# A change to a kernel

A Trainium2 kernel in raw Bass. Each change is traced through the code before it is run; then its result is given, and at the end why.

## The inputs

The reference program's inputs, by name, type and shape:

~~~text
x: float32 [2, 1024, 256]
ctx_1024: float32 [2, 64, 256]
L0_attn_W_in: float32 [256, 64]
L0_attn_b_in: float32 [64]
L0_attn_W_gate: float32 [256, 256]
L0_attn_b_gate: float32 [256]
L0_attn_W_out: float32 [256, 256]
L0_attn_b_out: float32 [256]
L0_attn_A: float32 [64, 64]
L0_attn_Bm: float32 [64, 64]
L0_attn_C: float32 [256, 64]
L0_attn_D: float32 [256, 64]
L0_xattn_Wq: float32 [256, 256]
L0_xattn_bq: float32 [256]
L0_xattn_Wk: float32 [256, 256]
L0_xattn_bk: float32 [256]
L0_xattn_Wv: float32 [256, 256]
L0_xattn_bv: float32 [256]
L0_xattn_Wo: float32 [256, 256]
L0_xattn_bo: float32 [256]
L0_ffn_Wr: float32 [256, 8]
L0_ffn_br: float32 [8]
L0_ffn_W_up: float32 [4, 256, 682]
L0_ffn_b_up: float32 [4, 682]
L0_ffn_W_down: float32 [8, 682, 256]
L0_ffn_b_down: float32 [8, 256]
~~~

## The kernel

This version passes the check below. Parts that the changes do not touch are left out, as marked.

~~~python
from contextlib import ExitStack
import concourse.bass as bass
from concourse import mybir
def decoder_block(
    nc, x, ctx, w_in, b_in, w_gate, b_gate, w_out, b_out, a_mat, b_mat, c_mat, d_mat,
    wq, bq, wk, bk, wv, bv, wo, bo, wr, br, w_up, b_up, w_down, b_down, out,
):
    F32, F32R, BF16 = mybir.dt.float32, mybir.dt.float32r, mybir.dt.bfloat16
    F16 = mybir.dt.float16
    I32, U32 = mybir.dt.int32, mybir.dt.uint32
    I16 = mybir.dt.int16
    ALU, ACT, AX = mybir.AluOpType, mybir.ActivationFunctionType, mybir.AxisListType
    B, T, D = x.shape
    P = 128
    KC = D // P
    TOK = B * T
    L = 8
    CH = T // L
    NT = TOK // P
    NB = 4
    BLK = TOK // NB
    TPB = BLK // P
    NS = w_in.shape[1]
# ... lines 24 to 26 left out
    PR = HD // 2
    E = wr.shape[1]
    TOP = TOK // E
    NG = w_up.shape[0]
    GS = E // NG
    F = w_up.shape[2]
    FC = -(-F // P)
    FP = FC * P
    FR = F - (FC - 1) * P
    assert 3 * FR + 2 == P
    RW = D + E
    EPS = 1e-5
    SCALE = DK ** -0.5
    ROUNDS = 15
    HIGH_ROUNDS = 7
    STEP = [2.0 ** (28 - 2 * r) for r in range(ROUNDS)]
    UNIT = [2.0 ** 16 if r < HIGH_ROUNDS else 1.0 for r in range(ROUNDS)]
    KQ = 3 * 32
    FAR = 4096
    PAIR = 2
    PAIRS = E // PAIR
    PR_ROWS = 16 * PAIR
    LAG = {"z1": -5, "mx": 2, "nmt": 6, "sc": 7, "pv": 11, "att": 12, "z2": 13, "x2t": 14, "lg": 15}
    LOW_BY_DVE = 2
# ... lines 51 to 56 stand in the diff
    es = ExitStack()
    with es:
        def dram(name, shape):
            return nc.dram_tensor(name, shape, F32, kind="Internal").ap()
        routed = dram("routed_rows", (TOK, RW))
        summed = dram("summed_rows", (TOK, D))
        top = [16512]
        def place(name, shape, dt, at=None):
            size = 2 if dt in (BF16, F16, I16) else 4
            for s in shape[1:]:
                size *= s
            size = -(-size // 32) * 32
            if at is None:
                at = top[0]
                top[0] += size
            assert at + size <= 229344, (name, at + size)
            t = nc.alloc_sbuf_tensor_at(name, shape, dt, offset=at)
            offset_of[name] = at
            end_of[name] = at + size
            return t
        offset_of, end_of = {}, {}
# ... lines 78 to 114 left out
        stack_sign = place("stack_sign", [P, 2], F32)
        stack_one = place("stack_one", [P, 2], F32)
# ... lines 117 to 122 left out
        b_up_c = place("b_up_c", [P, NG, FC], F32)
# ... lines 124 to 136 left out
        XH = place("XH", [P, NB, KC, BLK], F32R)
        XL = place("XL", [P, NB, KC, BLK], F32R)
        QH = place("QH", [P, 2, KC, BLK], F32R, offset_of["XH"])
        QL = place("QL", [P, 2, KC, BLK], F32R, offset_of["XL"])
        HU = place("HU", [P, TOK], F32)
        NMT = place("NMT", [P, 2, BLK], F32R, offset_of["HU"])
        X2T = place("X2T", [P, TPB, D], F32, end_of["NMT"])
        assert end_of["X2T"] <= end_of["HU"]
        PT1 = place("PT1", [P, PR, BLK], F32)
        X1 = [place(f"X1_{n}", [P, KC, BLK], F32, offset_of["PT1"] + 4096 * n if n < 2 else
                    offset_of["XL"] + 8192 + 4096 * (n - 2)) for n in range(NB)]
        G = place("G", [P, NB, KC, BLK], F32)
# ... lines 149 to 163 left out
        PW = place("PW", [NS, L + 1, NS], F32, offset_of["ATT"])
        PB = place("PB", [NS, 6, NS], F32, end_of["PW"])
# ... lines 166 to 177 left out
        stage = [offset_of["QS"]]
        def staged(name, shape, dt=F32):
            t = place(name, shape, dt, stage[0])
            stage[0] = end_of[name]
            assert stage[0] <= end_of["PT0"]
            return t
        win_s = staged("win_s", [P, KC, P])
        wg_s = staged("wg_s", [P, KC, D])
        wo_s = staged("wo_s", [P, KC, D])
        wk_s = staged("wk_s", [P, KC, D])
        wv_s = staged("wv_s", [P, KC, D])
        ab_s = staged("ab_s", [P, NS])
        mx_s = staged("mx_s", [P, P])
        cd_s = staged("cd_s", [P, KC, P])
        cdt_s = staged("cdt_s", [P, D])
        ctx_s = staged("ctx_s", [P, D])
        ctd_s = staged("ctd_s", [P, KC, B, 2, SE])
        kt_s = staged("kt_s", [P, KC, B * SE])
        kf_s = staged("kf_s", [P, KC, B, 2, SE])
        kh_s = staged("kh_s", [P, KC, B, 2, SE], F32R)
        kl_s = staged("kl_s", [P, KC, B, 2, SE], F32R)
# ... lines 199 to 218 stand in the diff
        Y = place("Y", [P, NT, D], F32)
        ROWS = [place("ROWS0", [P, TOK], F32R, offset_of["WUR"]), place("ROWS1", [P, TOK], F32R)]
        row_id = place("row_id", [P, TOK], I32, offset_of["Y"])
        own_row = place("own_row", [P, 2], F32)
        OUTH = place("OUTH", [P, 2, D], F32R, end_of["ROWS0"])
        OUTL = place("OUTL", [P, 2, D], F32R, end_of["OUTH"])
        BY_PE = 4
        assert end_of["OUTL"] <= end_of["WUR"]
        LAST_GROUPS = ((0, 4), (4, 4), (8, 4), (12, 2), (14, 2))
        LAST_BY_ACT = 3
        top[0] = offset_of["ML"]
        bits = place("bits", [P, 2, P], I32)
        HV = place("HV", [P, P], F32)
        LV = place("LV", [P, P], F32)
        left = place("left", [P, 2, P], F32)
        junk = place("junk", [P, 2, P], BF16)
        junk_a = place("junk_a", [P, P], BF16)
        junk_n = place("junk_n", [P, 3], BF16)
# ... lines 237 to 252 left out
        assert top[0] <= end_of["ML"]
        bank = [es.enter_context(nc.psum_tensor(f"bank{k}", [P, 512], F32)) for k in range(8)]
# ... lines 255 to 262 left out
        def live(g, stage):
            return 0 <= g - LAG[stage] < NT
        def batch_of(g, later):
            t = g - LAG["lg"] - later
            return t // TPB if 0 <= t < NT and t % TPB == TPB - 1 else None
        def block_of(g, stage):
            t = g - LAG.get(stage, 0)
            return t // TPB if 0 <= t < NT and t % TPB == 0 else None
        norm_order = []
        for g in UNITS:
            for which, stage in ((1, "z1"), (2, "z2")):
                if live(g, stage):
                    norm_order.append((which, g - LAG[stage]))
        norm_order += [(3, t) for t in range(NT)]
        norm_at = {what: k for k, what in enumerate(norm_order)}
# ... lines 278 to 287 left out
        for n in range(NB):
            if n + 1 < NB:
# ... lines 290 to 333 left out
        for g in UNITS:
            n = block_of(g, "x1t")
            if n is not None:
                for c in range(KC):
                    product(("x1t", n, c), c)
            if live(g, "z1"):
                product(("z1", g - LAG["z1"]), 6 + g % 2)
# ... lines 341 to 347 left out
            for half in range(2):
                if live(g, "sc"):
                    t = g - LAG["sc"]
                    product(("sc", t // TPB, 2 * (t % TPB) + half), 4 + half)
                if half == 1 and batch_of(g, 0) is not None:
                    product(("lg", batch_of(g, 0)), 2 if batch_of(g, 0) == NB - 1 else 1)
                if half == 1 and batch_of(g, 1) is not None:
                    product(("lgt", batch_of(g, 1)), 4 if batch_of(g, 1) >= NB - 2 else 1)
                if live(g, "mx"):
                    product(("mx", g - LAG["mx"], half), 2 + half)
                if half == 0 and block_of(g, "nmt") is not None:
                    product(("nmt", block_of(g, "nmt")), 0)
                if half == 0 and live(g, "pv"):
                    product(("pv", g - LAG["pv"]), 7)
            for c in range(KC):
                if block_of(g - c, "q") is not None:
                    product(("q", block_of(g - c, "q"), c), Q_BANK)
            if live(g, "att"):
                product(("att", g - LAG["att"]), 0)
            if live(g, "z2"):
                product(("z2", g - LAG["z2"]), 6)
            if live(g, "x2t"):
                product(("x2t", g - LAG["x2t"]), 1)
# ... lines 371 to 379 left out
        FPAIRS = FC // 2
        expert_steps = [("gt", 0)]
        for e in range(E):
            expert_steps.append(("up", e, 0))
            if e:
                expert_steps.append(("dn", e - 1))
            if 0 < e < E - 1:
                expert_steps.append(("gt", e + 1))
            expert_steps.append(("up", e, 1))
            if e == 0:
                expert_steps.append(("gt", 1))
            expert_steps.append(("up", e, 2))
        expert_steps.append(("dn", E - 1))
        UP_BANKS = (0, 1, 2, 7)
        for step in expert_steps:
            if step[0] == "up":
                product(step, UP_BANKS[(step[1] * FPAIRS + step[2]) % len(UP_BANKS)])
            if step == ("gt", 0):
                product("first_rows", 3)
            if step[0] == "gt":
                product(step, 5 + step[1] % 2)
            if step[0] == "dn":
                for h in range(2):
                    product(step + (h,), 3 + h)
        for q in range(NT // 2):
            product(("sum", q), (5, 6, 0, 1, 2, 7)[q % 6])
        def bank_of(name):
            return bank[turn_of[name][0]]
        def wait_filled(eng, name):
            k, u = turn_of[name]
            eng.wait_ge(filled[k], u + 1)
        def wait_moved(eng, name):
            k, u = turn_of[name]
            eng.wait_ge(moved[k], u + 1)
        def wait_up_low(eng, g):
# ... lines 415 to 420 stand in the diff
            return filled[turn_of[name][0]]
        def sem_moved(name):
            return moved[turn_of[name][0]]
        def added(t):
            q, i = divmod(t, 2)
            return Y[:, t, :] if q < BY_PE else bank_of(("sum", q))[:, i * D:(i + 1) * D]
        x_in = [sem(f"x_in{n}") for n in range(NB)]
        ab_in, cd_in, win_in, wg_in, wout_in, wq_in, wo_in = [
            sem(n) for n in ("ab_in", "cd_in", "win_in", "wg_in", "wout_in", "wq_in", "wo_in")]
        b_in_in = sem("b_in_in")
        kv_in, bias1_in, bias2_in = sem("kv_in"), sem("bias1_in"), sem("bias2_in")
        ident_made, pool_consts = sem("ident_made"), sem("pool_consts")
        ones_made = sem("ones_made")
        head_masks, masks_made = sem("head_masks"), sem("masks_made")
        win_zero, mx_made, starts_zero = sem("win_zero"), sem("mx_made"), sem("starts_zero")
        w_hi, w_lo = sem("w_hi"), sem("w_lo")
        xh_made, xb_added = sem("xh_made"), sem("xb_added")
        tw1_made = sem("tw1_made")
# ... lines 439 to 447 left out
        q_hi, qs_in = sem("q_hi"), [sem("qs_in0"), sem("qs_in1")]
        bo_added = sem("bo_added")
# ... lines 450 to 464 left out
        wu_in, wd_in = [sem("wu_in0"), sem("wu_in1")], [sem("wd_in0"), sem("wd_in1")]
        wd_masked, wu_zero, stack_masks = sem("wd_masked"), sem("wu_zero"), sem("stack_masks")
        wu_hi, wu_lo_pool, wu_lo_dve = sem("wu_hi"), sem("wu_lo_pool"), sem("wu_lo_dve")
        wd_hi, wd_lo, wd_lo_dve = sem("wd_hi"), sem("wd_lo"), sem("wd_lo_dve")
# ... lines 469 to 475 left out
        def chain(eng, s):
            count = [0]
            def link(ins):
                count[0] += 1
                ins.then_inc(s, 1)
                eng.wait_ge(s, count[0])
# ... lines 482 to 486 left out
        def _(sp):
            xr = by_tiles(x.rearrange("b t d -> (b t) d"))
            for n in range(NB):
# ... lines 490 to 496 left out
            with nc.allow_non_contiguous_dma(reason="short bias columns"):
# ... lines 498 to 509 left out
            with nc.allow_non_contiguous_dma(reason="short bias columns"):
# ... lines 511 to 515 left out
                full = (FC - 1) * P
                for g in range(NG):
                    sp.dma_start(b_up_c[:, g, 0:FC - 1], b_up[g, 0:full].rearrange("(c p) -> p c", p=P))\
                        .then_inc(bias2_in, 16)
                for k in range(3):
                    sp.dma_start(b_up_c[FR * k:FR * k + FR, :, FC - 1], b_up[:, full:F].rearrange("g p -> p g"))\
# ... lines 522 to 527 left out
            for q in range(PR // KC):
                for k, src in enumerate((kh_s, kl_s, kh_s)):
                    sp.dma_start(KS[32 * k:32 * k + 32].rearrange("p (c q) b n -> p c q (b n)", c=KC)[:, :, q, :].bitcast(F32),
                                 src[32 * q:32 * q + 32].rearrange("p c b h s -> p c (b h s)").bitcast(F32))\
                        .then_inc(ks_in, 16)
            for n in range(NB):
                r = n % 2
                wait_moved(sp, ("q", n, 0))
                wait_moved(sp, ("q", n, 1))
                if n >= 2:
                    wait_filled(sp, ("sc", n - 2, PR - 1))
                else:
                    sp.wait_ge(ks_in, KS_IN)
                    sp.wait_ge(km_made, 4)
                    sp.wait_ge(w_lo, 3)
                for q in range(PR // KC):
                    for k, src in enumerate((QH, QH, QL)):
                        sp.dma_start(QS[32 * k:32 * k + 32, r].rearrange("p (c q) n -> p c q n", c=KC)[:, :, q, :].bitcast(F32),
                                     src[32 * q:32 * q + 32, r].bitcast(F32)).then_inc(qs_in[r], 16)
                wait_moved(sp, ("nmt", n))
                if n >= 2:
                    wait_filled(sp, ("sc", n - 2, PR - 1))
# ... lines 550 to 556 stand in the diff
                    wait_up_low(sp, g - 2)
                wu = w_up[g].rearrange("(c p) f -> p c f", p=P)
                sp.dma_start(WUR[:, g % 2, :, 0:F], wu).then_inc(wu_in[g % 2], 16)
                for k in range(2):
                    sp.dma_start(WUR[:, g % 2, :, F + k * FR:F + k * FR + FR], wu[:, :, F - FR:F])\
                        .then_inc(wu_in[g % 2], 16)
            def load_down(e):
                if e >= 2:
                    sp.wait_ge(wd_hi, e - 1)
                    wait_down_low(sp, e - 2)
                full = (FC - 1) * P
                sp.dma_start(WDR[:, e % 2, 0:FC - 1, :],
                             w_down[e, 0:full, :].rearrange("(c p) n -> p c n", p=P))\
                    .then_inc(wd_in[e % 2], 16)
                for k in range(3):
                    sp.dma_start(WDR[FR * k:FR * k + FR, e % 2, FC - 1, :], w_down[e, full:F, :])\
                        .then_inc(wd_in[e % 2], 16)
                sp.dma_start(WDR[3 * FR:P, e % 2, FC - 1, :], b_down[e:e + 1, :].to_broadcast([2, D]))\
                    .then_inc(wd_in[e % 2], 16)
# ... lines 576 to 608 left out
        def _(pool):
# ... lines 610 to 627 left out
            for j, f in enumerate((-1.0, -1.0, -1.0, -2.0, -1.0, 2.25, 0.0, 0.0)):
# ... lines 629 to 631 left out
            link(pool.memset(low_count[:, 2:3], (P * NT - 2 * TOP + TOP) / 16.0))
# ... lines 633 to 652 left out
            for k, row in enumerate((FR, 2 * FR, 3 * FR, 3 * FR + 1)):
                link(pool.tensor_scalar(edge[:, k:k + 1], row_f[:], row - 0.5, None, ALU.is_gt))
            link(pool.memset(stack_one[:, 1:2], 0.0))
            link(pool.tensor_copy(stack_one[:, 0:1], edge[:, 2:3]))
# ... lines 657 to 659 left out
            link(pool.tensor_scalar(stack_sign[:], stack_low[:], -2.0, 1.0, ALU.mult, ALU.add))
            pool.tensor_tensor(stack_sign[:, 0:1], stack_sign[:, 0:1], edge[:, 2:3], ALU.subtract)\
# ... lines 662 to 664 left out
            for n in range(NB):
# ... lines 666 to 681 left out
            def scale(k, width=1, shifted=True):
                at = slice(k, k + width)
# ... lines 684 to 686 left out
                scaled[0] += 1
                pool.wait_ge(ln_pool, scaled[0])
                if shifted:
                    pool.tensor_scalar(shift[:, k:k + 1], mean_var[:, k, 0:1], rstd[:, k:k + 1], -1.0,
                                       ALU.mult, ALU.mult).then_inc(ln_scale, 1)
            def second_normalise(t):
                k = norm_at[2, t]
                wait_filled(pool, ("x2t", t))
                pool.tensor_scalar(X[:, t, 0:D], X[:, t, 0:D], mean_var[:, k, 0:1], rstd[:, k:k + 1],
                                   ALU.subtract, ALU.mult).then_inc(ln2_out, 1)
            for g in UNITS:
                n = block_of(g, "x1t")
                if live(g, "z1"):
                    scale(norm_at[1, g - LAG["z1"]])
                if n is not None:
                    if n == 0:
                        pool.wait_ge(bias2_in, 16 * (6 + NG))
                    wait_filled(pool, ("x1t", n, KC - 1))
# ... lines 705 to 710 stand in the diff
                    if 0 <= t - SECOND_LATER < NT - SECOND_LAST:
                        second_normalise(t - SECOND_LATER)
# ... lines 713 to 719 stand in the diff
                    .then_inc(wu_lo_pool, 1)
            def down_low(e):
                pool.wait_ge(wd_hi, e + 1)
                if e >= 3:
                    wait_filled(pool, ("dn", e - 3, 1))
                last = WDR[:, e % 2, FC - 1]
                pool.tensor_scalar(last, last, stack_low[:, 1:2], None, ALU.mult).then_inc(wd_masked, 1)
                pool.tensor_tensor(WDL[:, e % 3, 0:FC - 1], WDR[:, e % 2, 0:FC - 1],
                                   WDH[:, e % 3, 0:FC - 1].bitcast(F32), ALU.subtract)
                pool.wait_ge(wd_masked, e + 1)
                pool.tensor_tensor(WDL[:, e % 3, FC - 1], last, WDH[:, e % 3, FC - 1].bitcast(F32), ALU.add)\
                    .then_inc(wd_lo, 1)
            pool.wait_ge(stack_masks, 1)
            pool.iota(row_id[:], pattern=[[1, NT], [NT, P]], base=0, channel_multiplier=0).then_inc(rows_ready, 1)
            up_low(0)
            down_low(0)
            down_low(1)
            pool.wait_ge(routed_out, 16 * B)
# ... lines 738 to 745 left out
            for e in range(E - 1):
                if e:
                    pool.wait_ge(scattered[e - 1], 32)
                for h in range(2):
                    wait_moved(pool, ("dn", e, h))
# ... lines 751 to 753 left out
            for t, count in LAST_GROUPS:
                scale(2 * NT + t, count, shifted=False)
        @block.scalar
        def _(act):
            link = chain(act, act_step)
            with nc.allow_non_contiguous_dma(reason="short bias columns"):
# ... lines 760 to 765 left out
            def whole(w, src, arrived):
                act.wait_ge(arrived, 16)
                act.activation(w[0][:], src[:], ACT.Copy).then_inc(w_hi, 1)
            whole(WIN, win_s, win_in)
            def x_high(n):
                for c in range(KC):
                    wait_filled(act, ("xt", n, c))
                    act.activation(XH[:, n, c], bank_of(("xt", n, c))[:], ACT.Copy).then_inc(xh_made, 1)
            x_high(0)
            for n in range(NB):
                if n + 1 < NB:
# ... lines 777 to 780 left out
                act.activation(HU[NS:P, n * BLK:(n + 1) * BLK], bank_of(("u", n))[NS:P, :], ACT.Identity,
                               bias=b_in_c[NS:P, :]).then_inc(sem_moved(("u", n)), 1)
                m = POWERS[n]
                wait_filled(act, ("tw", m))
                act.activation(TW[:, n + 1, :], bank[5][0:NS, 0:NS], ACT.Copy).then_inc(moved[5], 1)
# ... lines 786 to 788 left out
            def gate_out(g):
                n, c = g // 2, g % 2
                wait_filled(act, ("gate", g))
                act.activation(G[:, n, c], bank_of(("gate", g))[:], ACT.Sigmoid,
                               bias=b_gate_c[:, c:c + 1]).then_inc(sem_moved(("gate", g)), 1)
            for i in range(L):
                if POWER_AT.get(i, 256) < 256:
                    m = POWER_AT[i]
                    wait_filled(act, ("tw", m))
                    act.activation(TW[:, 4 + i, :], bank[5][0:NS, 0:NS], ACT.Copy).then_inc(moved[5], 1)
                if i == 0:
                    act.wait_ge(bias1_in, 16 * 3)
                if i == 1:
                    wait_filled(act, "cd")
                    act.activation(cdt_s[:], bank[0][:, 0:D], ACT.Copy).then_inc(moved[0], 1)
                    wait_filled(act, "ctx")
                    for c in range(KC):
                        got = bank[1][:, c * P:(c + 1) * P].rearrange("p (b s) -> p b s", b=B)
                        last = act.activation(ctd_s[:, c], got.unsqueeze(2).to_broadcast([P, B, 2, SE]), ACT.Copy)
                    last.then_inc(moved[1], 1)
                if i == 4:
                    wait_filled(act, "w1")
                    act.activation(W1[:], bank[3][:, 0:D], ACT.Copy).then_inc(moved[3], 1)
# ... lines 812 to 816 left out
            for k in range(len(LEVELS)):
# ... lines 818 to 820 left out
                if k in KT_AT:
                    c = KT_AT[k]
                    wait_filled(act, ("kt", c))
                    act.activation(kt_s[:, c], bank[c][:, 0:B * SE], ACT.Identity, bias=bk_c[:, c:c + 1])\
                        .then_inc(moved[c], 1)
                if k == 2:
# ... lines 827 to 829 left out
                    for h in range(2):
                        act.activation(kf_s[:, :, :, h, :], got, ACT.Copy, scale=half_mask[:, h:h + 1])\
                            .then_inc(kf_made, 1)
                if k == 3:
                    act.wait_ge(kf_made, 2)
                    act.activation(kh_s[:], kf_s[:], ACT.Copy).then_inc(kh_made, 1)
            gate_out(3)
            def normalise(which, t):
                k = norm_at[which, t]
                act.wait_ge(*((ln_scale, t + 1) if which == 1 else (ln3_shift, t // 4 + 1)))
                r = Y[:, t, :] if which == 3 else X[:, t, 0:D]
                act.activation(r, added(t) if which == 3 else r, ACT.Identity, bias=shift[:, k:k + 1], scale=rstd[:, k:k + 1])\
                    .then_inc(ln1_out if which == 1 else ln3_out, 1)
            def exps(m, j):
                if j == 0 and m == 0:
                    act.wait_ge(ks_in, KS_IN)
                    act.wait_ge(km_made, 4)
                if j == 0 and m == 1:
                    wait_filled(act, ("q", 0, KC - 1))
                    wait_filled(act, ("q", 1, KC - 1))
                if j == 0 and m >= 2:
                    wait_filled(act, ("pv", TPB * (m - 1) - 1))
# ... lines 852 to 857 stand in the diff
            for g in UNITS:
                n = block_of(g, "x1t")
                if n is not None:
                    for c in range(KC):
                        wait_filled(act, ("x1t", n, c))
                        if n >= 2:
                            wait_filled(act, ("gate", 2 * n))
                            wait_filled(act, ("gate", 2 * n + 1))
                        act.activation(X1[n][:, c], bank[c][:], ACT.Copy).then_inc(moved[c], 1)
                if live(g - 1, "z1"):
                    normalise(1, g - 1 - LAG["z1"])
                for q in GATE_UNITS.get(g, ()):
                    gate_out(q)
                for half in range(2):
                    if live(g, "sc"):
                        t = g - LAG["sc"]
                        exps(t // TPB, 2 * (t % TPB) + half)
                    if half == 0 and block_of(g, "nmt") is not None:
# ... lines 876 to 883 left out
                        elif n >= 2:
                            wait_filled(act, ("sc", n - 2, 1))
                        act.activation(QS[KQ:P, n % 2, 0, :], bank[0][0:32, :], ACT.Copy).then_inc(qm_made, 1)
                        act.activation(NMT[0:32, n % 2, :], bank[0][0:32, :], ACT.Copy).then_inc(moved[0], 1)
                        wait_moved(act, ("nmt", n))
                        act.activation(QS[KQ:P, n % 2, 1, :], NMT[0:32, n % 2, :].bitcast(F32), ACT.Copy)\
                            .then_inc(qm_made, 1)
                for c in range(KC):
                    n = block_of(g - c, "q")
                    if n is not None:
                        wait_filled(act, ("q", n, c))
                        if n >= 2:
                            wait_filled(act, ("mx", TPB * (n - 1) - 1, KC - 1))
                            act.wait_ge(qs_in[n % 2], 16 * 3 * 4 * (n // 2))
                        act.activation(QH[:, n % 2, c], bank_of(("q", n, c))[:], ACT.Identity,
                                       bias=bq_c[:, c:c + 1]).then_inc(q_hi, 1)
                if live(g, "att"):
                    t = g - LAG["att"]
                    wait_filled(act, ("att", t))
                    if t >= 2:
                        wait_filled(act, ("z2", t - 2))
                    act.activation(ATH[:, t % 2], bank_of(("att", t))[:, 0:D], ACT.Copy).then_inc(ath_made, 1)
                n = batch_of(g, 0)
                if n is not None:
                    wait_filled(act, ("lg", n))
                    if n:
                        wait_filled(act, ("lgt", n - 1))
                    act.activation(LGT[:], bank_of(("lg", n))[:, 0:P], ACT.Copy).then_inc(sem_moved(("lg", n)), 1)
                if live(g, "x2t"):
                    t = g - LAG["x2t"]
                    wait_filled(act, ("x2t", t))
                    if t >= TPB and t % TPB == 0:
                        wait_filled(act, ("lg", t // TPB - 1))
                    act.activation(X2T[:, t % TPB, :], bank_of(("x2t", t))[:, 0:D], ACT.Copy)\
# ... lines 918 to 960 stand in the diff
                else:
                    act.wait_ge(high_made, 1)
                values = left[:, (r - 1) % 2] if r else HV[:]
                with nc.allow_low_precision(reason="whole numbers up to 128"):
                    act.activation(junk_a[:], values, ACT.Sign, bias=back[:, r - 1:r] if r else first[:],
                                   accum_out=cnt[:, r, 2:3]).then_inc(cnt_act, 1)
# ... lines 967 to 973 stand in the diff
                o = bank_of(("up", e, p))
                mid = o[:, :].rearrange("p (f n) -> p f n", f=2)
                g = e // GS
                wait_filled(act, ("up", e, p))
                for i in range(2):
                    f = 2 * p + i
                    w = P if f < FC - 1 else 3 * FR
                    last = act.activation(mid[0:w, i], mid[0:w, i], ACT.Silu, bias=b_up_c[0:w, g, f:f + 1])
                last.then_inc(mid_made, 1)
                if e >= 4 and p == 0:
                    wait_filled(act, ("dn", e - 4, 1))
                act.wait_ge(mid_made, FPAIRS * e + p + 1)
                if p < FPAIRS - 1:
                    act.activation(MH[:, e % 4, 2 * p:2 * p + 2], mid, ACT.Copy).then_inc(mh_made, 1)
                else:
                    act.activation(MH[:, e % 4, FC - 2], mid[:, 0], ACT.Copy)
                    act.activation(MH[:, e % 4, FC - 1], mid[:, 1], ACT.Identity, bias=stack_one[:, 0:1],
                                   scale=stack_sign[:, 0:1]).then_inc(mh_made, 1)
            for step in expert_steps:
                e = step[1]
                if step[0] == "gt":
                    if e == 0:
                        wait_filled(act, "first_rows")
                        act.activation(FTH[:, 0, :, 0:P], bank_of("first_rows")[:, 0:TOP].rearrange("p (c n) -> p c n", c=KC),
                                       ACT.Copy).then_inc(fth_made, 1)
                    wait_filled(act, step)
                    if e >= 4:
                        wait_filled(act, ("up", e - 4, FPAIRS - 1))
                    got = bank_of(step)[:, :].rearrange("p (c n) -> p c n", c=KC)
                    at = slice(P if e == 0 else 0, TOP)
                    act.activation(FTH[:, e % 4, :, at], got[:, :, at], ACT.Copy).then_inc(fth_made, 1)
                if step[0] == "up":
                    middle_high(*step[1:])
                    if step[2] == 0 and 3 <= e + 1 < E:
                        down_high(e + 1)
                    if step[2] == 1 and e % GS == 0 and 2 <= e // GS + 1 < NG:
                        up_high(e // GS + 1)
            for h in range(2):
                wait_filled(act, ("dn", E - 1, h))
                act.activation(OUTH[:, h], bank[3 + h][:, 0:D], ACT.Copy, scale=XG[:, NT - 2 + h, D + E - 1:D + E])\
# ... lines 1014 to 1017 left out
        def _(pe):
            order = [0] * 8
            def turn(name):
                k, u = turn_of[name]
                assert order[k] == u, name
# ... lines 1023 to 1039 left out
            ALLP = slice(None)
# ... lines 1041 to 1065 left out
            for n in range(NB):
                if n + 1 < NB:
# ... lines 1068 to 1098 left out
            for n in range(NB):
# ... lines 1100 to 1127 left out
            for k, d in enumerate(LEVELS):
# ... lines 1129 to 1201 left out
            def high_scores(t, c):
# ... lines 1203 to 1207 left out
                o = turn(("mx", t, c))
                pe.matmul(o[:, :], QH[:, n % 2, c, s * P:(s + 1) * P],
                          KM[:, n // 2, c].rearrange("p h k -> p (h k)"), start=True, stop=True)\
                    .then_inc(sem_filled(("mx", t, c)), 1)
# ... lines 1212 to 1218 left out
            def scores(m, j):
                r = m % 2
                if j == 0:
                    pe.wait_ge(ks_in, KS_IN)
                    pe.wait_ge(sel_in, 16 * B)
                    pe.wait_ge(qs_in[r], 16 * 3 * 4 * (m // 2 + 1))
# ... lines 1225 to 1228 left out
                o = turn(("sc", m, j))
                pe.matmul(o[:, :], KS[:, j, m // 2, :], QS[:, r, j, :], start=True, stop=True)\
                    .then_inc(sem_filled(("sc", m, j)), 1)
            def weighted(t, half):
# ... lines 1233 to 1237 left out
                for j in range(4 * half, 4 * half + 4):
                    if s == 0:
                        wait_moved(pe, ("sc", m, j))
# ... lines 1241 to 1284 left out
            for g in UNITS:
                if live(g, "z1"):
                    mixer_out(g - LAG["z1"])
                if block_of(g, "x1t") is not None:
# ... lines 1289 to 1297 left out
                for half in range(2):
                    if live(g, "sc"):
                        t = g - LAG["sc"]
                        scores(t // TPB, 2 * (t % TPB) + half)
                    if half == 1 and batch_of(g, 1) is not None and batch_of(g, 1) < NB - 2:
                        logits_transposed(batch_of(g, 1))
                    if live(g, "mx"):
                        high_scores(g - LAG["mx"], half)
                    if half == 0 and block_of(g, "nmt") is not None:
                        maxima_transposed(block_of(g, "nmt"))
                    if live(g, "pv"):
                        weighted(g - LAG["pv"], half)
                for c in range(KC):
                    if block_of(g - c, "q") is not None:
                        queries(block_of(g - c, "q"), c)
                if live(g, "att"):
                    attention_transposed(g - LAG["att"])
                if live(g, "z2"):
                    attention_out(g - LAG["z2"])
                if batch_of(g, 1) is not None and batch_of(g, 1) >= NB - 2:
                    logits_transposed(batch_of(g, 1))
                n = batch_of(g, 0)
                if n is not None and n < NB - 1:
                    logits(n, range(TPB))
                if n == NB - 1:
                    logits(n, (TPB - 1,))
                if g - LAG["x2t"] == NT - 1:
                    logits(NB - 1, range(TPB - 1))
                if live(g, "x2t"):
                    x2_transposed(g - LAG["x2t"])
# ... lines 1328 to 1397 left out
            def up(e, p):
                g = e // GS
                if p == 0:
                    if e % GS == 0:
                        pe.wait_ge(wu_hi, g + 1)
# ... lines 1403 to 1407 left out
                o = turn(("up", e, p))
                for i in range(2):
                    f = 2 * p + i
                    cols = slice(f * P, (f + 1) * P)
                    if (e, p, i) == (0, 0, 0):
                        for n, (w, x) in enumerate(((WUH, FTH), (WUL, FTH), (WUH, FTL))):
                            if x is FTL:
                                wait_moved(pe, "first_rows")
                                wait_moved(pe, ("gt", e))
                            for c in range(KC):
                                pe.matmul(o[:, 0:TOP], w[:, 0, c, cols], x[:, 0, c], start=(n == 0 and c == 0),
                                          stop=(n == 2 and c == KC - 1))
                        continue
                    last = split_matmuls(o[:, i * TOP:(i + 1) * TOP], [
                        ((WUH[:, g % 2, c, cols], WUL[:, g % 2, c, cols]), (FTH[:, e % 4, c], FTL[:, e % 4, c]))
                        for c in range(KC)])
                last.then_inc(sem_filled(("up", e, p)), 1)
            def down(e):
                pe.wait_ge(wd_hi, e + 1)
                wait_down_low(pe, e)
                for h, p in ((0, 0), (1, 0), (0, 1), (0, 2), (1, 1), (1, 2)):
                    o = turn(("dn", e, h)) if p == 0 else bank_of(("dn", e, h))
                    if h == 0:
                        wait_moved(pe, ("up", e, p))
                    cols = slice(h * P, (h + 1) * P)
                    for f in range(2 * p, 2 * p + 2):
                        if f < FC - 1:
                            for k, (a, b) in enumerate(((MH, WDH), (MH, WDL), (ML, WDH))):
                                pe.matmul(o[:, 0:D], a[:, e % 4, f, cols], b[:, e % 3, f],
                                          start=(f == 0 and k == 0), stop=False)
                        else:
                            pe.matmul(o[:, 0:D], ML[:, e % 4, f, cols], WDL[:, e % 3, f], start=False, stop=True)\
                                .then_inc(filled[3 + h], 1)
            for kind, *at in expert_steps:
                {"gt": tokens, "up": up, "dn": down}[kind](*at)
                if (kind, *at) == ("up", 0, 1):
                    slot_numbers(PAIRS - 1)
                if (kind, *at) == ("up", 0, 2):
                    row_numbers(PAIRS - 1)
            pe.wait_ge(rows_made, 2)
            for h in range(2):
                pe.wait_ge(outh_made, h + 1)
                wait_moved(pe, ("dn", E - 1, h))
            for q in range(NT // 2):
                o = turn(("sum", q))
                for i in range(2):
                    at = slice(i * D, (i + 1) * D)
                    t = slice((2 * q + i) * P, (2 * q + i + 1) * P)
# ... lines 1456 to 1465 left out
        def _(dve):
# ... lines 1467 to 1491 left out
            for n in range(NB):
                if n + 1 < NB:
# ... lines 1494 to 1503 left out
            def masks(part):
                if part == 0:
# ... lines 1506 to 1511 left out
                if part == 1:
# ... lines 1513 to 1515 left out
                if part == 3:
# ... lines 1517 to 1521 left out
                if part == 2:
                    link(dve.tensor_copy(step_f[:], tok_i[:]))
                    for b in range(B):
                        at = slice(b * NT // B, (b + 1) * NT // B)
                        dve.tensor_scalar(token_f[:, at], step_f[:, at], chunk_start[:, b:b + 1], None, ALU.add)
                if part == 4:
# ... lines 1528 to 1531 left out
                if part == 5:
# ... lines 1533 to 1537 left out
                if part >= 6:
                    a, b, sh = ((1, 2, 2), (2, 4, 4), (4, 8, 8), (8, ROUNDS, 16))[part - 6]
                    link(dve.tensor_scalar(steps[:, a:b, :], steps[:, 0:b - a, :], 2.0 ** -sh, None, ALU.mult))
                if part == 9:
# ... lines 1542 to 1559 left out
            for k, d in enumerate(LEVELS):
# ... lines 1561 to 1569 left out
                if k in V_AT:
# ... lines 1571 to 1574 left out
                    got, bias = [w.rearrange("p (j h d) -> p j h d", j=PR, h=2) for w in (bank[4 + b][:, 0:D], bv_all[:])]
                    dve.tensor_tensor(VB[0:SE, b, :, 0, 0:DK], got[0:SE, :, 0, :], bias[0:SE, :, 0, :], ALU.add)\
                        .then_inc(vb_made, 1)
                    dve.tensor_tensor(VB[SE:P, b, :, 1, 0:DK], got[SE:P, :, 1, :], bias[SE:P, :, 1, :], ALU.add)\
# ... lines 1579 to 1596 left out
            def add(which, t, name):
                if t % TPB == 0:
                    dve.wait_ge(xb_added if which == 1 else bo_added, t // TPB + 1)
# ... lines 1600 to 1610 left out
            def maxima(t, c):
                name = ("mx", t, c)
# ... lines 1613 to 1619 left out
            def maxima_high(t):
                for c in range(KC):
                    wait_moved(dve, ("mx", t, c))
# ... lines 1623 to 1631 left out
            def biased(n):
# ... lines 1633 to 1637 left out
                assert [norm_at[2, TPB * n + s] for s in range(TPB)] == list(range(k, k + TPB))
# ... lines 1639 to 1648 left out
            def largest(part):
                at = SOFTMAX_AT[part]
                wait_moved(dve, ("lgt", (NB - 2, NB - 1)[part]))
# ... lines 1652 to 1654 left out
            def probabilities(part):
                at = SOFTMAX_AT[part]
                dve.wait_ge(ex_made, part + 1)
# ... lines 1658 to 1673 left out
            for g in UNITS:
                z1, mx, pv, z2 = [g - LAG[k] for k in ("z1", "mx", "pv", "z2")]
# ... lines 1676 to 1684 left out
                if live(g, "mx"):
                    maxima(mx, 0)
                if live(g, "z1"):
                    statistics(1, z1, ("z1", z1))
                if live(g, "mx"):
                    maxima(mx, 1)
# ... lines 1691 to 1693 left out
                if n is not None and n < NB - 2:
                    biased(n)
                if live(g, "mx"):
                    maxima_high(mx)
                if live(g, "pv"):
                    inverse_sums(pv)
                if live(g, "mx"):
                    maxima_low(mx)
                if live(g, "pv"):
                    attended(pv)
                for c in range(KC):
                    n = block_of(g - c, "q")
                    if n is not None:
# ... lines 1707 to 1710 left out
                if live(g, "att"):
                    t = g - LAG["att"]
# ... lines 1713 to 1722 left out
                if n is not None and n >= NB - 2:
                    biased(n)
                for part in TABLES_AT.get(g, ()):
                    masks(part)
# ... lines 1727 to 1730 left out
            phase2_over(dve)
# ... lines 1732 to 1756 left out
            for r in range(ROUNDS):
# ... lines 1758 to 1779 left out
                dve.scalar_tensor_tensor(junk_n[:], bank_of(name)[:, 0:3], TOP - 0.5, steps[:, r, 0:3], ALU.is_ge,
# ... lines 1781 to 1823 left out
            def by_slot(k):
                rows = slice(0, PR_ROWS)
# ... lines 1826 to 1847 left out
            def experts_out(e):
                for h in range(2):
                    s = 2 * e + h
                    wait_filled(dve, ("dn", e, h))
# ... lines 1852 to 1855 left out
            def middle_low(e, p):
                o = bank_of(("up", e, p))
                mid = o[:, :].rearrange("p (f n) -> p f n", f=2)
                dve.wait_ge(mh_made, FPAIRS * e + p + 1)
                if p < FPAIRS - 1:
                    fs = slice(2 * p, 2 * p + 2)
                    dve.tensor_tensor(ML[:, e % 4, fs], mid, MH[:, e % 4, fs].bitcast(F32), ALU.subtract)\
                        .then_inc(sem_moved(("up", e, p)), 1)
                else:
                    dve.tensor_tensor(ML[:, e % 4, FC - 2], mid[:, 0], MH[:, e % 4, FC - 2].bitcast(F32), ALU.subtract)
                    dve.scalar_tensor_tensor(ML[:, e % 4, FC - 1], mid[:, 1], stack_low[:, 0:1],
                                             MH[:, e % 4, FC - 1].bitcast(F32), ALU.mult, ALU.add)\
                        .then_inc(sem_moved(("up", e, p)), 1)
            def down_low(e):
                dve.wait_ge(wd_hi, e + 1)
                dve.tensor_tensor(WDL[:, e % 3, 0:FC - 1], WDR[:, e % 2, 0:FC - 1],
                                  WDH[:, e % 3, 0:FC - 1].bitcast(F32), ALU.subtract)
                dve.scalar_tensor_tensor(WDL[:, e % 3, FC - 1], WDR[:, e % 2, FC - 1], stack_low[:, 1:2],
                                         WDH[:, e % 3, FC - 1].bitcast(F32), ALU.mult, ALU.add)\
                    .then_inc(wd_lo_dve, 1)
            for step in expert_steps:
                e = step[1]
                if step[0] == "gt":
                    got = bank_of(step)[:, :].rearrange("p (c n) -> p c n", c=KC)
                    if e == 0:
                        dve.wait_ge(fth_made, 1)
                        dve.tensor_tensor(FTL[:, 0, :, 0:P], bank_of("first_rows")[:, 0:TOP].rearrange("p (c n) -> p c n", c=KC),
                                          FTH[:, 0, :, 0:P].bitcast(F32), ALU.subtract).then_inc(sem_moved("first_rows"), 1)
                    dve.wait_ge(fth_made, e + 2)
                    at = slice(P if e == 0 else 0, TOP)
                    dve.tensor_tensor(FTL[:, e % 4, :, at], got[:, :, at], FTH[:, e % 4, :, at].bitcast(F32),
                                      ALU.subtract).then_inc(sem_moved(step), 1)
                if step == ("up", 0, 0):
                    one_hots(PAIRS - 1)
                    numbered(PAIRS - 1)
                if step[0] == "up":
                    middle_low(*step[1:])
                    if step == ("up", 0, 1):
                        by_slot(PAIRS - 1)
                    if step == ("up", 0, 2):
# ... lines 1896 to 1898 left out
                    if step[2] == 2 and e % GS == 0 and e // GS + 1 < NG:
                        g = e // GS + 1
                        dve.wait_ge(wu_hi, g + 1)
                        dve.tensor_tensor(WUL[:, g % 2], WUR[:, g % 2], WUH[:, g % 2].bitcast(F32),
# ... lines 1903 to 1909 left out
                if step[0] == "dn" and e < E - 1:
# ... lines 1911 to 1935 left out
            def last_shift(group):
                t0, count = LAST_GROUPS[group]
                at = slice(2 * NT + t0, 2 * NT + t0 + count)
# ... lines 1939 to 1976 left out
~~~

## The check

Each version is built for the chip and then run in the instruction-level simulator with its race detector on. The run must end, and the outputs must be finite and agree with the reference within bounds. A version can fail by a data race, a semaphore race, a deadlock, NaN or inf, wrong values, a read of memory that it has not written, or a refusal by the build. The simulator fills memory that was never written with NaN and refuses most reads of bytes that still belong to an earlier tile.

## Change 1, to the kernel above

~~~diff
--- before.py
+++ after.py
@@ -51,6 +51,7 @@
     SECOND_LATER = 2
     SECOND_LAST = 4
     CENTRE_UNIT = -4
+    RAW_UNIT = NT + LAG["sc"]
     UNITS = range(LAG["z1"], NT + LAG["lg"] + 1)
     LEVELS = [1 << k for k in range(7)]
     SOFTMAX_AT = (slice(0, NT - TPB), slice(NT - TPB, NT))
@@ -199,20 +200,21 @@
         sel_s = staged("sel_s", [32, PR, 2, SE])
         top[0] = PHASE3
         idx = place("idx", [P, NT], I32)
+        WUR = place("WUR", [P, 2, KC, FP], F32)
+        WDR = place("WDR", [P, 2, FC, D], F32)
         XG = place("XG", [P, NT, RW], F32)
+        assert end_of["WDR"] <= offset_of["X1_2"]
         FTH = place("FTH", [P, 4, KC, TOP], F32R, offset_of["X"])
         FTL = place("FTL", [P, 4, KC, TOP], F32R, end_of["FTH"])
+        ML = place("ML", [P, 4, FC, TOP], F32R)
         MH = place("MH", [P, 4, FC, TOP], F32R)
-        ML = place("ML", [P, 4, FC, TOP], F32R)
         OHH = place("OHH", [P, PAIRS, NT, 16, PAIR], F16, offset_of["MH"] + 2 * FC * TOP * 4)
         OHL = place("OHL", [P, PAIRS, NT, 16, PAIR], F16, end_of["OHH"])
         OHT = place("OHT", [P, PAIRS, NT, 16, PAIR], F16, end_of["OHL"])
         token_b = place("token_b", [P, NT, PR_ROWS], F16, offset_of["MH"] + FC * TOP * 4)
         assert end_of["OHT"] <= end_of["MH"]
-        WUR = place("WUR", [P, 2, KC, FP], F32)
         WUH = place("WUH", [P, 2, KC, FP], F32R)
         WUL = place("WUL", [P, 2, KC, FP], F32R)
-        WDR = place("WDR", [P, 2, FC, D], F32)
         WDH = place("WDH", [P, 3, FC, D], F32R)
         WDL = place("WDL", [P, 3, FC, D], F32R)
         OUT = place("OUT", [P, 4, D], F32)
@@ -415,6 +417,11 @@
             eng.wait_ge(*((wu_lo_pool, 1) if g == 0 else (wu_lo_dve, g)))
         def wait_down_low(eng, e):
             eng.wait_ge(*((wd_lo, e + 1) if e < LOW_BY_DVE else (wd_lo_dve, e + 1 - LOW_BY_DVE)))
+        def queries_over(eng):
+            wait_filled(eng, ("mx", NT - 1, KC - 1))
+            eng.wait_ge(bo_added, NB)
+            for r in range(2):
+                eng.wait_ge(qs_in[r], 16 * 3 * 4 * (NB // 2))
         def phase2_over(eng):
             wait_moved(eng, ("lgt", NB - 1))
         def sem_filled(name):
@@ -550,7 +557,7 @@
                 sp.dma_start(QS[KQ:P, r, 2:PR, :].bitcast(F32),
                              NMT[0:32, r:r + 1, :].to_broadcast([32, PR - 2, BLK]).bitcast(F32))\
                     .then_inc(qm_in[r], 16)
-            phase2_over(sp)
+            queries_over(sp)
             def load_up(g):
                 if g >= 2:
                     sp.wait_ge(wu_hi, g - 1)
@@ -705,6 +712,9 @@
                     xs = X[:, TPB * n:TPB * (n + 1), 0:D]
                     pool.tensor_tensor(xs, xs, bo_all[:].unsqueeze(1).to_broadcast([P, TPB, D]), ALU.add)\
                         .then_inc(bo_added, 1)
+                if g == RAW_UNIT:
+                    queries_over(pool)
+                    pool.memset(WUR[:, :, :, F + 2 * FR:FP], 0.0).then_inc(wu_zero, 1)
                 if live(g, "z2"):
                     t = g - LAG["z2"]
                     scale(norm_at[2, t], shifted=False)
@@ -713,7 +723,6 @@
             for t in range(NT - SECOND_LAST, NT):
                 second_normalise(t)
             phase2_over(pool)
-            pool.memset(WUR[:, :, :, F + 2 * FR:FP], 0.0).then_inc(wu_zero, 1)
             def up_low(g):
                 pool.wait_ge(wu_hi, g + 1)
                 pool.tensor_tensor(WUL[:, g % 2], WUR[:, g % 2], WUH[:, g % 2].bitcast(F32), ALU.subtract)\
@@ -852,6 +861,31 @@
                 wait_filled(act, ("sc", m, j))
                 act.activation(PT[m % 2][:, j, :], bank_of(("sc", m, j))[:], ACT.Exp, scale=SCALE)\
                     .then_inc(sem_moved(("sc", m, j)), 1)
+            def down_high(e, part=None):
+                if part in (None, 0):
+                    act.wait_ge(wd_in[e % 2], 80 * (e // 2 + 1))
+                    if e >= 3:
+                        wait_filled(act, ("dn", e - 3, 1))
+                for p, (f, n) in enumerate(((0, 2), (2, 2), (4, 1)) if part is not None else ((0, FC - 1),)):
+                    if part in (None, p):
+                        act.activation(WDH[:, e % 3, f:f + n], WDR[:, e % 2, f:f + n], ACT.Copy)
+                if part in (None, 3):
+                    act.activation(WDH[:, e % 3, FC - 1], WDR[:, e % 2, FC - 1], ACT.Identity,
+                                   bias=stack_one[:, 1:2], scale=stack_sign[:, 1:2]).then_inc(wd_hi, 1)
+            def up_high(g, part=None, half=None):
+                if part in (None, 0) and half in (None, 0):
+                    act.wait_ge(wu_in[g % 2], 48 * (g // 2 + 1))
+                    if g == 0:
+                        act.wait_ge(wu_zero, 1)
+                    if g >= 2:
+                        wait_filled(act, ("up", GS * (g - 1) - 1, FPAIRS - 1))
+                if part is None:
+                    act.activation(WUH[:, g % 2], WUR[:, g % 2], ACT.Copy).then_inc(wu_hi, 1)
+                else:
+                    at = slice(0, FP) if half is None else slice(half * FP // 2, (half + 1) * FP // 2)
+                    last = act.activation(WUH[:, g % 2, part, at], WUR[:, g % 2, part, at], ACT.Copy)
+                    if part == KC - 1 and half in (None, 1):
+                        last.then_inc(wu_hi, 1)
             def exponentials(part):
                 act.wait_ge(lm_made, part + 1)
                 act.activation(ex[:, SOFTMAX_AT[part]], lm[:, SOFTMAX_AT[part]], ACT.Exp).then_inc(ex_made, 1)
@@ -918,43 +952,24 @@
                         .then_inc(sem_moved(("x2t", t)), 1)
                     if t == NT - 2:
                         exponentials(0)
+                    if t == NT - 1:
+                        up_high(0, 0, 0)
+            up_high(0, 0, 1)
+            up_high(0, 1, 0)
             exponentials(1)
             act.activation(warm[:], half_mask[:, 0:1], ACT.Sign)
             act.wait_ge(s2_made, 2)
             act.activation(X[:, :, D:RW], S2[:], ACT.Copy).then_inc(routed_made, 1)
-            def down_high(e, part=None):
-                if part in (None, 0):
-                    act.wait_ge(wd_in[e % 2], 80 * (e // 2 + 1))
-                    if e >= 3:
-                        wait_filled(act, ("dn", e - 3, 1))
-                for p, (f, n) in enumerate(((0, 2), (2, 2), (4, 1)) if part is not None else ((0, FC - 1),)):
-                    if part in (None, p):
-                        act.activation(WDH[:, e % 3, f:f + n], WDR[:, e % 2, f:f + n], ACT.Copy)
-                if part in (None, 3):
-                    act.activation(WDH[:, e % 3, FC - 1], WDR[:, e % 2, FC - 1], ACT.Identity,
-                                   bias=stack_one[:, 1:2], scale=stack_sign[:, 1:2]).then_inc(wd_hi, 1)
-            def up_high(g, part=None, half=None):
-                if part in (None, 0) and half in (None, 0):
-                    act.wait_ge(wu_in[g % 2], 48 * (g // 2 + 1))
-                    if g == 0:
-                        act.wait_ge(wu_zero, 1)
-                    if g >= 2:
-                        wait_filled(act, ("up", GS * (g - 1) - 1, FPAIRS - 1))
-                if part is None:
-                    act.activation(WUH[:, g % 2], WUR[:, g % 2], ACT.Copy).then_inc(wu_hi, 1)
-                else:
-                    at = slice(0, FP) if half is None else slice(half * FP // 2, (half + 1) * FP // 2)
-                    last = act.activation(WUH[:, g % 2, part, at], WUR[:, g % 2, part, at], ACT.Copy)
-                    if part == KC - 1 and half in (None, 1):
-                        last.then_inc(wu_hi, 1)
+            up_high(0, 1, 1)
             def tokens_spread():
                 act.activation(token_b[:], token_f[:].unsqueeze(2).to_broadcast([P, NT, PR_ROWS]), ACT.Copy)\
                     .then_inc(step_made, 1)
             act.wait_ge(stack_masks, 1)
             act.wait_ge(masks_made, 1)
-            beside = {1: (tokens_spread,), 2: (up_high, 0, 0, 0), 3: (up_high, 0, 0, 1), 4: (up_high, 0, 1, 0), 5: (up_high, 0, 1, 1),
-                      6: (down_high, 0, 0), 7: (down_high, 0, 1), 8: (down_high, 0, 2), 9: (down_high, 0, 3),
-                      10: (down_high, 1, 0), 11: (down_high, 1, 1), 12: (down_high, 1, 2), 13: (down_high, 1, 3)}
+            beside = {1: (tokens_spread,)}
+            for n in range(8):
+                beside[2 + n] = (down_high, n // 4, n % 4)
+            beside.update({10: (up_high, 1, 0, 0), 11: (up_high, 1, 0, 1), 12: (up_high, 1, 1, 0), 13: (up_high, 1, 1, 1)})
             for r in range(ROUNDS):
                 if r:
                     wait_moved(act, ("tot", r - 1))
@@ -967,7 +982,6 @@
                 if r in beside:
                     what, *at = beside[r]
                     what(*at)
-            up_high(1)
             down_high(2)
             act.activation(warm[:], half_mask[:, 0:1], ACT.Silu)
             def middle_high(e, p):
~~~

### Trace

1. Hunks in order.
- `RAW_UNIT = NT + LAG["sc"]` is a new schedule constant.
- `WUR` and `WDR` move to just behind `idx`; `XG`, `MH`, `WUH`, `WUL` change address, `ML` now precedes `MH`, and an assert bounds `WDR`.
- `queries_over` is added. It waits on `filled` of mx(NT-1, KC-1), `bo_added` and both `qs_in`.
- SP uses it instead of `phase2_over` before the weight loads.
- Pool's memset of the `WUR` tail columns, with `wu_zero`, moves into the unit loop.
- ACT's `down_high` and `up_high` are defined earlier; `up_high(0)` runs at the end of phase 2; `beside` is renumbered; `up_high(1)` moves into the rounds.

2. Sizes. `LAST_GROUPS` totals 16 tiles, so NT=16, TOK=2048, BLK=512, TPB=4. `o[:, i * TOP:(i + 1) * TOP]` with two halves in a 512-column bank fits TOP=256, so E=8, D=256, KC=2, RW=264. `3 * FR + 2 == P` gives FR=42; FPAIRS=3 gives FC=6, FP=768, F=682. WUR is 2·2·768·4=12288 bytes, WDR 2·6·256·4=12288, XG 16·264·4=16896, MH and ML 24576 each, idx 64.

3. Addresses relative to PHASE3. Before: XG 64, MH 16960, ML 41536, WUR 66112, WUH 78400, WUL 90688, WDR 102976, WDH 115264. After: WUR 64, WDR 12352, XG 24640, ML 41536, MH 66112, WUH 90688, WUL 102976, WDH 115264. ML and everything from WDH onward stay put. The tables placed at `offset_of["ML"]` (`bits`, `HV`, `left` and the rest), some possibly written in phase 2 by `masks`, therefore keep their bytes. The total does not grow.

4. Does the new assert hold? WDR ends at PHASE3+24640. X1_2 sits at `offset_of["XL"] + 8192`; if XL directly follows XH, that is XH+24576. The assert needs PHASE3 to lie at least 64 bytes before XH. Were PHASE3 equal to XH, the build would stop by 64 bytes. The line defining PHASE3 is left out. The wait on `bo_added` guards `bo_all`, which makes sense only if PHASE3 reaches below XH into the constants. This leans towards holding, but the printed lines do not prove it.

5. Who uses the bytes of WUR and WDR when SP starts the loads? Given step 4, the printed tenants are XH/XL, QH and QL. In the printed lines QH is read by mx matmuls and by the DMAs to QS, QL by the latter. Last mx reader: mx(15,1), awaited through `filled`; the TensorE page of the Trainium skill says matmuls complete in program order, so earlier ones are finished too. The q products reading X1 precede it as well.

6. Does 16·3·4·(NB//2)=384 count all DMA reads? Each n issues PR//KC=4 times 3 DMAs of 16, i.e. 192; r=0 covers n=0,2 and r=1 covers n=1,3, so 384 each is the full total. Those DMAs were issued after `wait_moved(sp, ("q", n, c))`, hence after QL was written. The DMA page states that only the full count means the data landed, and the full count is awaited here.

7. `bo_added`: Pool increments once per block, n=0..3 at g=0,4,8,12, and NB=4 is awaited. That covers its reads of `bo_all`. Other constants between PHASE3 and XH stand in left-out lines, so `br`-like tenants used by `biased` cannot be ruled out.

8. Can Pool or SP deadlock? RAW_UNIT=23. mx(15,1) is at g=17; SP's block n=3 needs sc(1,7) at g=14, q(3,·) at g=12 and 13, and nmt(3) at g=18; `bo_added` reaches 4 at g=12. None needs Pool work from unit 23 or later, so Pool passes. SP formerly waited on lgt; it now waits on strictly earlier events. `load_up(0)` and `load_up(1)` have no other waits.

9. Do memset and loads overlap? The DMAs write columns 0:682, 682:724, 724:766; the memset writes `F + 2 * FR:FP` = 766:768. These are disjoint, so their order is irrelevant. Three DMAs give `wu_in` 48, as `up_high` expects, with `wu_zero` for g=0 covering both slots.

10. `up_high(0, 0, 0)` on ACT now runs at g=14+15=29. It waits on `wu_in[0]` ≥48 and `wu_zero` ≥1, both independent of ACT from g=29 on. The parts are (0,0),(0,1),(1,0),(1,1): columns 0:384 and 384:768 for each c, with `wu_hi` on the last. All are written in queue order, and each half once.

11. What lives at WUH (PHASE3+90688 to 102976) while phase 2 still runs? XH 16384, XL 16384, HU 8192, PT1 16384 (PR=8) and G 16384 end 73728 past XH, if packed in printed order. WUH slot 0 (6144 bytes) therefore lands in buffers whose lines are left out, around QS. For QS, KS and PT readers, ACT has waited on x2t(15), and all sc and pv matmuls lie before it on PE. Still active are, among others, X2T (inside HU, outside WUH), the router weights, LGT, and the softmax tables; `S2`, `lm` and `ex` have no printed addresses. A clash is possible only on unseen lines.

12. Pool's `up_low(0)` writes WUL after its own `phase2_over` and `wu_hi` ≥1. WUL moved into the old WDR bytes, which the old code also first wrote after that same point. MH holds OHH and `token_b`; `tokens_spread` still runs in round 1, after ACT's `s2_made` wait. XG at 24640 covers X1_2 and HU, but its gathers depend on routed rows, after X2T has been read for the logits.

13. Rounds. `down_high(0, ·)` takes rounds 2–5, `down_high(1, ·)` 6–9, `up_high(1, ·)` 10–13; all keys are below ROUNDS=15. `wd_hi` reaches 2 and `wu_hi` 2. Pool's order is `wu_hi` 1, `wd_hi` 1, `wd_hi` 2, all reached earlier than before. `up_high(1)` needs `wu_in[1]` ≥48, from an unguarded load. DVE waits `wu_hi` ≥ g+1=2 for WUL g=1, still met. `down_high(2)` waits on `wd_in[0]` 160, whose load needs `wd_hi` 1 and Pool's `wd_lo` 1; neither depends on later ACT work.

14. ROWS0 (8192), OUTH and OUTL (2048 each) sum to 12288, exactly WUR's size, so `end_of["OUTL"] <= end_of["WUR"]` holds. They follow WUR to its new address, and their waits are untouched.

15. Operands: the moved ACT copies keep their fp32 to fp32r shape in SBUF, and the memset stays on Pool in SBUF. `RAW_UNIT` is defined after `LAG`; `queries_over` reads semaphores defined before any call.

16. Weighing: no printed line gives a fault. The riskiest new access is SP's early write of WUR and WDR over QH and QL, closed by mx(15,1) and `qs_in` ≥384. Next is the early WUH write, closed for attention buffers by x2t(15). Residual risk is a hidden tenant (race) or the 64-byte assert. The forecast is a pass.

Verdict before the run: it passes the check (chance of passing: 72 in 100).

### Result

The version passed the check. It also gave the right result on a Trainium2 chip.

## Why change 1 passed

A near version failed with a data race:

~~~text
RaceCondition: Single-core race (core 0)
WRITE(WUR_168) without proper synchronization with prior op READ(bo_all_106) which is Pool instruction #115, but this WRITE is only synchronized with Pool instructions through #114. The current op is SDMA packets on HWDGE queue of SP (qSPDynamicHW) engines 0,1,2,3,4,5,6,7,8,9,10,11,12,13,14,15 (#94 on engine 0).
Prior Instruction I-677 :  PL TensorTensor wait:S[filled1]>=14 out=[dt.float32@X_104_set+3168:[[4224, 128], [264, 4], [1, 256]]] in=[dt.float32@X_104_set+3168:[[4224, 128], [264, 4], [1, 256]], dt.float32@bo_all_106_set:[[256, 128], [0, 4], [1, 256]]] op=AluOpType.add  update:S[bo_added]++1
[cut]
~~~

From that version to this one:

~~~diff
--- before.py
+++ after.py
@@ -420,4 +420,5 @@
         def queries_over(eng):
             wait_filled(eng, ("mx", NT - 1, KC - 1))
+            eng.wait_ge(bo_added, NB)
             for r in range(2):
                 eng.wait_ge(qs_in[r], 16 * 3 * 4 * (NB // 2))
~~~

The move puts `WUR` directly behind `idx`, over bytes that phase 2 still uses, and SP's weight loads now start after `queries_over` instead of `phase2_over`. The easiest break is `bo_all`: Pool still reads it when it adds the bias to the tiles of a block.

The near version shows this. Its message names a WRITE of `WUR_168` by SP's DMA against Pool's READ of `bo_all_106`. The operand starts at 3168 = 12·264, so it is the add for tiles 12 to 15, the last block (n=3). SP was synchronized with Pool only through #114; the add is #115.

That version waited on mx(15,1) and both `qs_in`. Those order the readers of QH and QL, but neither follows from Pool's add, which itself waits only on x1t.

The added line `eng.wait_ge(bo_added, NB)` closes it: each add ends in `.then_inc(bo_added, 1)`, there are four, and NB is 4.

In the kernel before the change, `phase2_over` waited for lgt(3). That most likely came after DVE's own wait on `bo_added` in `add`; the path between is partly left out. The deciding rule comes from the message and the code: a DMA write over bytes that another engine reads needs a semaphore that follows the last read.

The trace in hindsight. The forecast was right. Step 7 decided it: four increments of `bo_added` cover Pool's reads of `bo_all`. Step 16 ranked QH and QL as the riskiest overlap, though the near run failed on `bo_all`.

Step 10 is right: "now runs at g=14+15=29". The call stands under `if t == NT - 1`, so t=15 and g=14+15=29; 28 is the unit of `exponentials(0)`. Its waits are met.

Step 4 left PHASE3 open; the build settles that the assert holds, and the message confirms that `WUR` overlaps `bo_all`. Steps 7 and 11 left hidden tenants open; the run found no race there. Steps 11 and 12 rested partly on left-out lines: the placement around WUH and the gathers into XG.

To carry over. When a buffer is moved over bytes of an earlier phase and its load starts sooner, list every tenant of those bytes, small constants such as a bias included, and check that the new wait follows the last read by each engine. A wait for the matmuls and DMAs does not cover a Pool read that they do not follow.
